# Transformer layer with conditioned layer norm, attention and feed-forward

A Trainium2 kernel in raw Bass, and a series of changes to it. Each change is traced through the code, then its result is given.

The layer runs in hand-synchronised blocks: the first turns the conditioning rows into scale and shift and splits weights into high and low float32r parts, the next does attention, the last the feed-forward part. Attention is a software pipeline of 64 steps `tau` per batch, 16 heads by 4 key tiles, in which `live` says which of the previous, current and next batches have work in the pass. TensorE forms scores for row maxima in `S`, shifted scores in `ST` and value products in `U`; ScalarE takes exponentials and empties banks, VectorE makes maxima and low parts, GpSimd normalises, and DMAs restack heads. Each head's `U` goes through `u_sb` into `halves`, where the two value halves are added and multiplied by the reciprocal sums. Within a block, order between engines comes from counting semaphores, whose thresholds in attention are computed from batch, head and tile.

## The inputs

The reference program's inputs, by name, type and shape:

~~~text
x: float32 [16, 512, 512]
cond_1024: float32 [16, 512]
L0_cond_ln1_w: float32 [512]
L0_cond_ln1_b: float32 [512]
L0_cond_ln2_w: float32 [512]
L0_cond_ln2_b: float32 [512]
L0_cond_wq: float32 [512, 512]
L0_cond_bq: float32 [512]
L0_cond_wk: float32 [512, 512]
L0_cond_bk: float32 [512]
L0_cond_wv: float32 [512, 512]
L0_cond_bv: float32 [512]
L0_cond_wo: float32 [512, 512]
L0_cond_bo: float32 [512]
L0_cond_wt_attn: float32 [512, 1024]
L0_cond_bt_attn: float32 [1024]
L0_cond_wt_ffn: float32 [512, 1024]
L0_cond_bt_ffn: float32 [1024]
L0_cond_w1: float32 [512, 2048]
L0_cond_b1: float32 [2048]
L0_cond_w2: float32 [2048, 512]
L0_cond_b2: float32 [512]
~~~

## The kernel

This version passes the check below. Parts that the changes do not touch are left out, as marked.

~~~python
from contextlib import ExitStack
import concourse.bass as bass
from concourse import mybir
ALU = mybir.AluOpType
ACT = mybir.ActivationFunctionType
AX = mybir.AxisListType
F32 = mybir.dt.float32
F32R = mybir.dt.float32r
P = 128
HI, LO = 0, 1
PASSES = [(HI, HI), (HI, LO), (LO, HI)]
Q_LO, Q_HI, K_HI, K_LO = range(4)
STACK_PARTS = [slice(Q_HI, K_HI + 1), slice(Q_LO, K_HI + 1, 2), slice(Q_HI, K_LO + 1, 2)]
EPS = 1e-5
DMA = 16
def r(ap):
    return ap.bitcast(F32R)
def wait(eng, sem, value):
    if isinstance(value, int) and value <= 0:
        return
    eng.wait_ge(sem, value)
def waits(eng, met, *pairs):
    for _, value in pairs:
        if not isinstance(value, int):
            eng.compute_val(value)
    eng.wait_ge(met, 1)
    for sem, value in pairs:
        wait(eng, sem, value)
def conditioned_layer(nc, x, cond, ln1_w, ln1_b, ln2_w, ln2_b, wq, bq, wk, bk, wv, bv, wo, bo,
                      wt_attn, bt_attn, wt_ffn, bt_ffn, w1, b1, w2, b2, attn_out, out):
    NB, T, D = x.shape
    F = w1.shape[1]
    HD = 32
    NH = D // HD
    TT = T // P
    KD = D // P
    KF = F // P
    HG = P // HD
    NG = NH // HG
    RING = 8
    SUB = 4
    VW = 2 * HD + 1
    SCALE = float(HD) ** -0.5
    assert TT == SUB and KD == SUB and NG == SUB and NH == 16 and T == 512 and D == 512
    VECS = [("ln1_w", ln1_w), ("ln1_b", ln1_b), ("ln2_w", ln2_w), ("ln2_b", ln2_b), ("bq", bq), ("bk", bk),
# ... lines 46 to 53 left out
    with ExitStack() as whole:
        def sb(ctx, name, shape):
            return ctx.enter_context(nc.sbuf_tensor(name, shape, F32))
        def sem(name):
            return whole.enter_context(nc.semaphore(name))
# ... lines 59 to 67 left out
        ps = [whole.enter_context(nc.psum_tensor(f"ps{i}", [P, 512], F32)) for i in range(8)]
# ... lines 69 to 83 left out
        with nc.Block() as block:
            @block.sync
            def _(sp):
                for name, v in VECS:
                    n = v.shape[0] // P
                    sp.dma_start(vec_rows[col[name]:col[name] + n, :],
                                 v.rearrange("(r c) -> r c", c=P)).then_inc(vec_landed, DMA)
                sp.dma_start(cond_rows[:], cond).then_inc(cond_landed, DMA)
                for n, w in (("k", wk), ("q", wq), ("v", wv), ("o", wo)):
                    sp.dma_start(w_raw[n][:], w.rearrange("(k p) n -> p k n", p=P)).then_inc(w_landed[n], DMA)
                sp.wait_ge(w_lo_done, 4)
            @block.gpsimd
            def _(pool):
                pool.memset(ident[:], 0.0).then_inc(ident_zero, 1)
                pool.wait_ge(ident_zero, 1)
                pool.affine_select(out=ident[:], in_=ident[:], compare_op=ALU.not_equal, fill=1.0, base=0,
                                   pattern=[[-1, P]], channel_multiplier=1).then_inc(ident_done, 1)
                pool.memset(minus_half[:], -0.5).then_inc(half_done, 1)
                pool.wait_ge(half_done, 1)
            @block.tensor
            def _(pe):
                pe.wait_ge(ident_done, 1)
                pe.wait_ge(vec_landed, DMA * len(VECS))
                pe.transpose(ps[0][:, 0:n_vec], vec_rows[:], ident[0:n_vec, 0:n_vec]).then_inc(vec_turned, 1)
                pe.wait_ge(cond_landed, DMA)
                for k in range(KD):
                    last = pe.transpose(ps[1][:, k * NB:(k + 1) * NB], cond_rows[:, k * P:(k + 1) * P],
                                        ident[0:NB, 0:NB])
                last.then_inc(cond_turned, 1)
                pe.wait_ge(condT_done, 1)
                pe.wait_ge(wt_landed, 2 * DMA)
                for i in range(2):
                    for m in range(2 * KD):
                        for k in range(KD):
                            last = pe.matmul(ps[2][:, (8 * i + m) * NB:(8 * i + m + 1) * NB],
                                             wt_raw[i][:, k, m * P:(m + 1) * P], condT[:, k, :],
                                             start=(k == 0), stop=(k == KD - 1))
                last.then_inc(mod_ready, 1)
            @block.scalar
            def _(act):
                for i, w in enumerate((wt_attn, wt_ffn)):
                    act.dma_start(wt_raw[i][:], w.rearrange("(k p) n -> p k n", p=P)).then_inc(wt_landed, DMA)
                for n in ("k", "q", "v", "o"):
                    act.wait_ge(w_landed[n], DMA)
                    act.activation(r(w_at[n][:, HI]), w_raw[n][:], ACT.Copy).then_inc(w_hi_done, 1)
            @block.vector
            def _(dve):
                dve.wait_ge(vec_turned, 1)
                dve.tensor_copy(vec[:], ps[0][:, 0:n_vec]).then_inc(vec_done, 1)
                dve.wait_ge(cond_turned, 1)
                dve.tensor_copy(condT[:].rearrange("p k b -> p (k b)"), ps[1][:, 0:KD * NB]).then_inc(condT_done, 1)
                for i, n in enumerate(("k", "q", "v", "o")):
                    dve.wait_ge(w_hi_done, i + 1)
                    dve.tensor_tensor(r(w_at[n][:, LO]), w_raw[n][:], w_at[n][:, HI], ALU.subtract).then_inc(w_lo_done, 1)
                dve.wait_ge(mod_ready, 1)
                dve.wait_ge(vec_done, 1)
                step = 0
                for i, (w_c, b_c, t_c) in enumerate(((col["ln1_w"], col["ln1_b"], col["bt_attn"]),
                                                    (col["ln2_w"], col["ln2_b"], col["bt_ffn"]))):
                    for f in range(KD):
                        shift_ps = ps[2][:, (8 * i + f) * NB:(8 * i + f + 1) * NB]
                        scale_ps = ps[2][:, (8 * i + KD + f) * NB:(8 * i + KD + f + 1) * NB]
                        dve.tensor_scalar(one_plus[:], scale_ps, vec[:, t_c + KD + f:t_c + KD + f + 1], 1.0,
                                          ALU.add, ALU.add).then_inc(mod_step, 1)
                        dve.wait_ge(mod_step, step + 1)
                        dve.tensor_scalar(mod[:, i, 0, f, :], one_plus[:], vec[:, w_c + f:w_c + f + 1], None,
                                          ALU.mult).then_inc(mod_step, 1)
                        dve.tensor_scalar(shift_part[:], one_plus[:], vec[:, b_c + f:b_c + f + 1],
                                          vec[:, t_c + f:t_c + f + 1], ALU.mult, ALU.add).then_inc(mod_step, 1)
                        dve.wait_ge(mod_step, step + 3)
                        dve.tensor_tensor(mod[:, i, 1, f, :], shift_part[:], shift_ps, ALU.add).then_inc(mod_step, 1)
                        step += 4
                        dve.wait_ge(mod_step, step)
# ... lines 157 to 165 left out
        halves = sb(part1, "halves", [P, 2, 2, T])
        recip_b = sb(part1, "recip_b", [P, T])
        rows = sb(part1, "rows", [P, T])
        sums = sb(part1, "sums", [HG * 16, T // 16])
        recips = sb(part1, "recips", [HG * 16, T // 16])
        attnT = sb(part1, "attnT", [P, 2, NG, T])
        xz = sb(part1, "xz", [P, TT, D])
        xt = sb(part1, "xt", [P, T])
        y_sb = sb(part1, "y_sb", [P, 2, D])
        neg_max = sb(part1, "neg_max", [P, 2, TT, 2])
        ST, S, G, TR, U = ps[0:2], ps[2:4], ps[4:6], ps[6], ps[7]
        def whole_slot(t):
            return [SUB * t + s for s in range(SUB)]
        UNITS = [("k", 0, 2, whole_slot(0)), ("q", 0, 2, whole_slot(1)), ("v", 0, 2, whole_slot(2)),
                 ("v", 0, 3, whole_slot(3)), ("k", 0, 3, whole_slot(4)), ("q", 0, 3, whole_slot(5)),
                 ("o", -1, 0, [24, 25, 26]), ("o", -1, 1, [27, 28, 29]), ("o", -1, 2, [30, 31, 32]),
                 ("o", -1, 3, [33, 34, 35]), ("k", 1, 0, whole_slot(9)), ("q", 1, 0, whole_slot(10)),
                 ("v", 1, 0, whole_slot(11)), ("k", 1, 1, whole_slot(12)), ("q", 1, 1, whole_slot(13)),
                 ("v", 1, 1, [56, 58, 60, 61])]
        EVACUATED_AT = {i: subs[-1] + 1 for i, (_, _, _, subs) in enumerate(UNITS)}
        EVACUATED_AT[13] = 53
        TURNS = sorted([(SUB * t + 1, "neg", (t + 2) // NH, (t + 2) % NH // 2) for t in range(0, NH, 2)]
                       + [(27, "x", 1, 0), (29, "x", 1, 1), (31, "x", 1, 2), (35, "x", 1, 3)])
        X_COPY_AT = {28: 0, 30: 1, 32: 2, 36: 3}
        ATTN_AT = {37: (0, 0), 49: (0, 1), 1: (-1, 2), 17: (-1, 3)}
        RECIP_AT = {23: (0, 0), 39: (0, 1), 55: (0, 2), 7: (-1, 3)}
        STACK_AT = {0: [(0, 7)], 10: [(0, 8)], 11: [(0, 9)], 13: [(0, 10)], 16: [(0, 11)],
                    26: [(0, 12)], 27: [(0, 13)], 29: [(0, 14)], 32: [(0, 15)],
                    45: [(1, 0)], 47: [(1, 1)], 48: [(1, 2)], 49: [(1, 3)],
                    57: [(1, 4)], 58: [(1, 5)], 60: [(1, 6)]}
        st_ready, exp_done, split_done, av_done = sem("st_ready"), sem("exp_done"), sem("split_done"), sem("av_done")
        s_ready, max_done = sem("s_ready"), sem("max_done")
        neg_turned, neg_copied = sem("neg_turned"), sem("neg_copied")
        neg_landed = [sem(f"neg_landed{i}") for i in range(2)]
        u_copied, halves_added, normed = sem("u_copied"), sem("halves_added"), sem("normed")
        halves_landed = [sem(f"halves_landed{i}") for i in range(2)]
        sum_landed = [sem(f"sum_landed{i}") for i in range(2)]
        recip_done, recip_row_landed, recip_b_landed = sem("recip_done"), sem("recip_row_landed"), sem("recip_b_landed")
        attn_hi, attn_lo = sem("attn_hi"), sem("attn_lo")
# ... lines 205 to 246 left out
        def passes(eng, one_pass):
# ... lines 248 to 253 left out
            one_pass(NB, {-1})
        def lagging(tau, lag):
            u = tau - lag
            return (0 if u >= 0 else -1), (u % 64) // SUB, u % SUB
        ones_done = sem("ones_done")
        with nc.Block() as block:
            @block.tensor
            def _(pe):
                pe.wait_ge(ones_done, 2)
                def project(b, i, part):
                    kind, rel, n, subs = UNITS[i]
                    bank, bb = G[i % 2], b + rel
# ... lines 266 to 276 left out
                    elif kind == "v":
                        half, tile = n // 2, 2 * (n % 2) + part // 2
                        o = bank[:, (part // 2) * 256:(part // 2) * 256 + 256]
                        for k in (2 * (part % 2), 2 * (part % 2) + 1):
                            for j, (a, c) in enumerate(PASSES):
                                last = pe.matmul(o, r(xnT[:, a, k, tile * P:(tile + 1) * P]),
                                                 r(w_at["v"][:, c, k, half * 256:half * 256 + 256]),
                                                 start=(k == 0 and j == 0), stop=(k == KD - 1 and j == 2))
                        if part == 3:
                            last.then_inc(v_ready, 1)
                    else:
                        for m in range(4 * part, 4 * part + 4):
                            g, j = m // 3, m % 3
                            a, c = PASSES[j]
                            if n == 0 and j == 0:
                                wait(pe, attn_lo, NG * bb + g + 1)
                            last = pe.matmul(bank[:], r(attnT[:, a, g, n * P:(n + 1) * P]),
                                             r(w_at["o"][:, c, g, :]), start=(m == 0), stop=(m == 11))
                        if part == 2:
                            last.then_inc(o_ready, 1)
                def attend(b, live, tau):
                    rel, h, kt = lagging(tau, 3)
                    if rel in live:
                        n = 64 * (b + rel) + SUB * h + kt
                        wait(pe, split_done, n + 1)
                        if kt == 0:
                            wait(pe, u_copied, NH * (b + rel) + h)
                        if kt == 0 and h % 8 == 0:
                            wait(pe, v_lo, 4 * (b + rel) + 2 + h // 4)
                        pe.matmul(U[0:VW, :], r(v_op[:, kt, h, :]), r(p_hi[:, kt, :]),
                                  start=(kt == 0), stop=False)
                        pe.matmul(U[0:VW, :], r(v_op[:, kt, h, :]), r(p_lo[:, kt, :]),
                                  start=False, stop=(kt == TT - 1)).then_inc(av_done, 1)
                def one_pass(b, live):
                    for tau in range(64):
                        t, s = tau // SUB, tau % SUB
                        if 0 in live:
                            n = 64 * b + tau
                            wait(pe, exp_done, n - 1)
                            if s == 0 and t % 2 == 0:
                                wait(pe, neg_landed[t // 2 % 2], DMA * (4 * b + t // 4 + 1))
                            pe.matmul(ST[tau % 2][:], r(stack[0:97, t % RING, 1, s * P:(s + 1) * P]),
                                      r(stack[0:97, t % RING, 0, :]), start=True, stop=True).then_inc(st_ready, 1)
                        rel, h = (t + 4) // NH, (t + 4) % NH
                        if rel in live:
                            m = 64 * (b + rel) + SUB * h + s
                            wait(pe, max_done, m - 1)
                            if s == 0:
                                wait(pe, stack_landed[h % RING], 3 * DMA * (2 * (b + rel) + h // RING + 1))
                            pe.matmul(S[tau % 2][:], r(stack[0:96, h % RING, 0, s * P:(s + 1) * P]),
                                      r(stack[0:96, h % RING, 1, :]), start=True, stop=True).then_inc(s_ready, 1)
                        if s == 2:
                            attend(b, live, tau)
                        for i, (_, rel, _, subs) in enumerate(UNITS):
                            if tau in subs and rel in live:
                                project(b, i, subs.index(tau))
                        for i, (at, kind, rel, n) in enumerate(TURNS):
                            if at != tau or rel not in live:
                                continue
                            if kind == "neg":
                                wait(pe, max_done, 64 * (b + rel) + 8 * n + 8)
                                wait(pe, *turn_bank_freed(b, i))
                                for q in range(TT):
                                    last = pe.transpose(TR[0:2, q * P:(q + 1) * P], neg_max[:, n % 2, q, :], ident[:])
                                last.then_inc(neg_turned, 1)
                            else:
                                wait(pe, z_done, TT * (b + rel + 1))
                                wait(pe, *turn_bank_freed(b, i))
                                for q in range(TT):
                                    last = pe.transpose(TR[:, q * P:(q + 1) * P], xz[:, q, n * P:(n + 1) * P], ident[:])
                                last.then_inc(x_turned, 1)
                        if s != 2:
                            attend(b, live, tau)
                passes(pe, one_pass)
            @block.scalar
            def _(act):
                def evacuate(b, i):
                    kind, rel, n, _ = UNITS[i]
                    bank, bb = G[i % 2], b + rel
                    if kind in "qk":
                        wait(act, qk_ready, unit_index(kind, bb, n) + 1)
                        if kind == "k":
                            for j in range(HG):
                                wait(act, stack_landed[(n + 1) % 2 * HG + j], 3 * DMA * (2 * bb + (n + 1) // 2))
                        part, bias = (K_HI, col["bk"]) if kind == "k" else (Q_HI, col["bq"])
                        act.activation(r(staging[:, part, :]), bank[:], ACT.Identity,
                                       bias=vec[:, bias + n:bias + n + 1]).then_inc(qk_hi, 1)
                    elif kind == "v":
                        wait(act, v_ready, 4 * bb + n + 1)
                        wait(act, av_done, 64 * bb - 32 if n < 2 else 64 * bb)
                        k, h = 2 * (n % 2), 8 * (n // 2)
                        act.activation(r(v_op[:, k:k + 2, h:h + 8, 0:HD]),
                                       bank[:].rearrange("p (k h e) -> p k h e", k=2, h=8), ACT.Copy).then_inc(v_hi, 1)
                    else:
                        wait(act, o_ready, 4 * bb + n + 1)
                        wait(act, y_stored[n % 2], DMA * (2 * bb + n // 2))
                        act.activation(y_sb[:, n % 2, :], bank[:], ACT.Copy).then_inc(y_copied, 1)
                def one_pass(b, live):
                    for tau in range(64):
                        t, s = tau // SUB, tau % SUB
                        if 0 in live:
                            n = 64 * b + tau
                            wait(act, st_ready, n + 1)
                            wait(act, av_done, n - 3)
                            act.activation(r(p_hi[:, tau % 4, :]), ST[tau % 2][:], ACT.Exp, scale=SCALE)
                        if s == 2:
                            rel, h = (0, t - 1) if t >= 1 else (-1, NH - 1)
                            if rel in live:
                                bb = b + rel
                                wait(act, av_done, 64 * bb + SUB * h + 4)
                                wait(act, halves_landed[h % 2], 2 * DMA * (8 * bb + h // 2))
                                wait(act, sum_landed[h % 2], DMA * (8 * bb + h // 2))
                                act.activation(u_sb[:, h % 2, :], U[0:VW, :], ACT.Copy).then_inc(u_copied, 1)
                        if 0 in live:
                            wait(act, split_done, n - 1)
                            act.activation(p_full[:, tau % 2, :], ST[tau % 2][:], ACT.Exp,
                                           scale=SCALE).then_inc(exp_done, 1)
                        for at, kind, rel, n in TURNS:
                            if kind == "neg" and at + 1 == tau and rel in live:
                                bb = b + rel
                                wait(act, neg_turned, 8 * bb + n + 1)
                                wait(act, neg_landed[n % 2], DMA * (4 * bb + n // 2))
                                p0 = 64 * (n % 2)
                                act.activation(r(rows[p0:p0 + 2, :]), TR[0:2, :], ACT.Copy).then_inc(neg_copied, 1)
                        if tau in X_COPY_AT and 1 in live:
                            f, bb = X_COPY_AT[tau], b + 1
                            wait(act, x_turned, KD * bb + f + 1)
                            wait(act, xn_lo, KD * bb + f)
                            act.activation(xt[:], TR[:], ACT.Identity, bias=mod[:, 0, 1, f, bass.ds(bb, 1)],
                                           scale=mod[:, 0, 0, f, bass.ds(bb, 1)]).then_inc(xt_copied, 1)
                        for i, (_, rel, _, _) in enumerate(UNITS):
                            if EVACUATED_AT[i] == tau and rel in live:
                                evacuate(b, i)
                        if tau in ATTN_AT and ATTN_AT[tau][0] in live:
                            rel, g = ATTN_AT[tau]
                            bb = b + rel
                            wait(act, normed, NG * bb + g + 1)
                            wait(act, o_ready, 4 * bb)
                            act.activation(r(attnT[:, HI, g, :]), halves[:, g % 2, 0, :], ACT.Identity,
                                           bias=vec[:, col["bv"] + g:col["bv"] + g + 1]).then_inc(attn_hi, 1)
                passes(act, one_pass)
            @block.vector
            def _(dve):
                dve.memset(v_op[:, :, :, 2 * HD:VW], 1.0).then_inc(ones_done, 1)
                dve.memset(stack[96:97, :, 1, :], 1.0).then_inc(ones_done, 1)
                def evacuate(b, i):
                    kind, rel, n, _ = UNITS[i]
                    bank, bb = G[i % 2], b + rel
                    if kind in "qk":
                        wait(dve, qk_hi, unit_index(kind, bb, n) + 1)
                        hi, lo, bias = (K_HI, K_LO, col["bk"]) if kind == "k" else (Q_HI, Q_LO, col["bq"])
                        dve.scalar_tensor_tensor(r(staging[:, lo, :]), bank[:], vec[:, bias + n:bias + n + 1],
                                                 staging[:, hi, :], ALU.add, ALU.subtract).then_inc(qk_lo, 1)
                    elif kind == "v":
                        wait(dve, v_hi, 4 * bb + n + 1)
                        k, h = 2 * (n % 2), 8 * (n // 2)
                        dve.tensor_tensor(r(v_op[:, k:k + 2, h:h + 8, HD:2 * HD]),
                                          bank[:].rearrange("p (k h e) -> p k h e", k=2, h=8),
                                          v_op[:, k:k + 2, h:h + 8, 0:HD], ALU.subtract).then_inc(v_lo, 1)
                def one_pass(b, live):
                    for tau in range(64):
                        t, s = tau // SUB, tau % SUB
                        for i, (_, rel, _, _) in enumerate(UNITS):
                            if EVACUATED_AT[i] + 1 == tau and rel in live:
                                evacuate(b, i)
                        rel, h = (t + 4) // NH, (t + 4) % NH
                        if rel in live:
                            bb = b + rel
                            wait(dve, s_ready, 64 * bb + SUB * h + s + 1)
                            if s == 0 and h % 2 == 0:
                                wait(dve, neg_turned, 8 * bb + h // 2 - 1)
                            dve.tensor_reduce(neg_max[:, h // 2 % 2, s, h % 2:h % 2 + 1], S[tau % 2][:], AX.X,
                                              ALU.max, negate=True).then_inc(max_done, 1)
                        rel, h, kt = lagging(tau, 1)
                        if rel in live:
                            n = 64 * (b + rel) + SUB * h + kt
                            wait(dve, exp_done, n + 1)
                            dve.tensor_tensor(r(p_lo[:, kt, :]), p_full[:, kt % 2, :], p_hi[:, kt, :],
                                              ALU.subtract).then_inc(split_done, 1)
                        if 1 in live and tau in (8, 10, 12, 14):
                            i = (tau - 8) // 2
                            wait(dve, x_landed, DMA * (b + 2))
                            wait(dve, mv_done, TT * (b + 1))
                            dve.bn_stats(stats[:, i, :], xz[:, i, :]).then_inc(stats_done, 1)
                        if 1 in live and tau in (9, 11, 13, 15):
                            i = (tau - 9) // 2
                            waits(dve, half_done, (stats_done, TT * (b + 1) + i + 1),
                                  (z_done, TT * (b + 1)))
                            dve.bn_aggr(mean_var[:, i, :], stats[:, i, :]).then_inc(mv_done, 1)
# ... lines 466 to 475 left out
                        if tau in RECIP_AT and RECIP_AT[tau][0] in live:
                            rel, g = RECIP_AT[tau]
                            bb = b + rel
                            for i in range(2):
                                wait(dve, sum_landed[i], DMA * (8 * bb + 2 * g + 2))
                            wait(dve, recip_row_landed, DMA * (NG * bb + g))
                            dve.reciprocal(recips[:], sums[:]).then_inc(recip_done, 1)
                        if tau - 1 in ATTN_AT and ATTN_AT[tau - 1][0] in live:
                            rel, g = ATTN_AT[tau - 1]
                            bb = b + rel
                            wait(dve, attn_hi, NG * bb + g + 1)
                            dve.scalar_tensor_tensor(r(attnT[:, LO, g, :]), halves[:, g % 2, 0, :],
                                                     vec[:, col["bv"] + g:col["bv"] + g + 1], attnT[:, HI, g, :],
                                                     ALU.add, ALU.subtract).then_inc(attn_lo, 1)
                passes(dve, one_pass)
            @block.gpsimd
            def _(pool):
                def normalise(bb, g):
                    waits(pool, half_done, (recip_done, NG * bb + g + 1))
                    pool.dma_start(rows[32:32 + HG, :], recips[:]).then_inc(recip_row_landed, DMA)
                    waits(pool, half_done, (recip_row_landed, DMA * (NG * bb + g + 1)))
                    for j in range(HG):
                        pool.dma_start(recip_b[HD * j:HD * (j + 1), :],
                                       rows[32 + j:33 + j, :].unsqueeze(1).broadcast_to([1, HD, T])
                                       ).then_inc(recip_b_landed, DMA)
                    for i in range(2):
                        wait(pool, halves_landed[i], 2 * DMA * (8 * bb + 2 * g + 2))
                    a = halves[:, g % 2, 0, :]
                    pool.tensor_tensor(a, a, halves[:, g % 2, 1, :], ALU.add).then_inc(halves_added, 1)
                    wait(pool, halves_added, NG * bb + g + 1)
                    wait(pool, recip_b_landed, HG * DMA * (NG * bb + g + 1))
                    pool.tensor_tensor(a, a, recip_b[:], ALU.mult).then_inc(normed, 1)
                def one_pass(b, live):
                    if -1 in live:
                        normalise(b - 1, 3)
                    if 1 in live:
                        bb = b + 1
                        waits(pool, half_done, (mv_done, TT * (bb + 1)))
                        pool.tensor_scalar(neg_mean[:], mean_var[:, :, 0], -1.0, 0.0, ALU.mult, ALU.add).then_inc(moments_done, 1)
                        pool.tensor_scalar(var_eps[:], mean_var[:, :, 1], EPS, 1.0, ALU.add, ALU.mult).then_inc(moments_done, 1)
                        wait(pool, moments_done, 2 * (bb + 1))
                        pool.tensor_tensor(rstd[:], var_eps[:], minus_half[:], ALU.pow).then_inc(rstd_done, 1)
                        waits(pool, half_done, (rstd_done, bb + 1))
                        for i in range(TT):
                            pool.tensor_scalar(xz[:, i, :], xz[:, i, :], neg_mean[:, i:i + 1], rstd[:, i:i + 1],
                                               ALU.add, ALU.mult).then_inc(z_done, 1)
                    if 0 in live:
                        for g in range(3):
                            normalise(b, g)
                passes(pool, one_pass)
            @block.sync
            def _(sp):
                def one_pass(b, live):
                    for tau in range(64):
                        t, s = tau // SUB, tau % SUB
                        if tau == 0 and 1 in live:
                            waits(sp, half_done, (x_turned, KD * (b + 1)))
                            sp.dma_start(xz[:], x_v[bass.ds(b + 1, 1)].rearrange("o p t d -> (o p) t d")
                                         ).then_inc(x_landed, DMA)
                        for rel, h in STACK_AT.get(tau, ()):
                            if rel not in live:
                                continue
                            bb, g, j = b + rel, h // HG, h % HG
                            waits(sp, half_done, (qk_lo, 2 * KD * bb + 2 * g + 2),
                                  (st_ready, 64 * bb + SUB * (h - RING) + 4))
                            for i, parts in enumerate(STACK_PARTS):
                                sp.dma_start(stack[HD * i:HD * (i + 1), h % RING, :, :],
                                             staging[HD * j:HD * (j + 1), parts, :]).then_inc(stack_landed[h % RING], DMA)
                        if s == 0:
                            rel, h = (0, t - 2) if t >= 2 else (-1, t + NH - 2)
                            if rel in live:
                                bb, j = b + rel, h % HG
                                waits(sp, half_done, (u_copied, NH * bb + h + 1),
                                      (recip_done, NG * bb + h // HG))
                                sp.dma_start(sums[16 * j:16 * j + 16, :], u_sb[2 * HD:VW, h % 2, :]
                                             ).then_inc(sum_landed[h % 2], DMA)
                                g = h // HG
                                if j == 0:
                                    waits(sp, half_done, (attn_lo, NG * bb + g - 1))
                                for c in range(2):
                                    sp.dma_start(halves[HD * j:HD * (j + 1), g % 2, c, :],
                                                 u_sb[HD * c:HD * (c + 1), h % 2, :]).then_inc(halves_landed[h % 2], DMA)
                        for at, kind, rel, n in TURNS:
                            if kind == "neg" and at + 2 == tau and rel in live:
                                bb, p0 = b + rel, 64 * (n % 2)
                                wait(sp, neg_copied, 8 * bb + n + 1)
                                h = 2 * n % RING
                                sp.dma_start(stack[96:97, h:h + 2, 0, :], rows[p0:p0 + 2, :]
                                             ).then_inc(neg_landed[n % 2], DMA)
                        for i, (kind, rel, n, _) in enumerate(UNITS):
                            if kind == "o" and EVACUATED_AT[i] + 1 == tau and rel in live:
                                bb = b + rel
                                waits(sp, half_done, (y_copied, 4 * bb + n + 1))
                                sp.dma_start(y_v[bass.ds(bb, 1), :, n, :].rearrange("o p d -> (o p) d"),
                                             y_sb[:, n % 2, :]).then_inc(y_stored[n % 2], DMA)
                passes(sp, one_pass)
                for i in range(2):
                    sp.wait_ge(y_stored[i], DMA * 2 * NB)
        part1.close()
# ... lines 575 to 583 left out
        PIECES = []
# ... lines 585 to 592 left out
        with nc.Block() as block:
            @block.sync
            def _(sp):
                for i, (src, _, shape) in enumerate(PIECES):
                    wait(sp, fw_lo, i - 1)
                    sp.dma_start(shape(raw[i % 2][:]), src).then_inc(fw_landed[i % 2], DMA)
            @block.scalar
            def _(act):
                for i, (_, dst, shape) in enumerate(PIECES):
                    act.wait_ge(fw_landed[i % 2], DMA * (i // 2 + 1))
                    act.activation(r(dst[HI]), shape(raw[i % 2][:]), ACT.Copy).then_inc(fw_hi, 1)
            @block.vector
            def _(dve):
                for i, (_, dst, shape) in enumerate(PIECES):
                    dve.wait_ge(fw_hi, i + 1)
                    dve.tensor_tensor(r(dst[LO]), shape(raw[i % 2][:]), dst[HI], ALU.subtract).then_inc(fw_lo, 1)
                dve.wait_ge(fw_lo, len(PIECES))
# ... lines 610 to 618 left out
        ACC, HB, TB = ps[0:4], ps[4:6], ps[6:8]
        TURN_AT = {8: 0, 9: 1, 10: 2, 11: 3}
# ... lines 621 to 636 left out
        with nc.Block() as block:
            @block.tensor
            def _(pe):
                def one_pass(b, par, live):
                    for c in range(KF):
                        if 0 in live:
                            wait(pe, gelu_done, KF * b + c - 1)
                            for k in range(KD):
                                if c == 0:
                                    wait(pe, fn_lo, KD * b + k + 1)
                                for j, (a, d) in enumerate(PASSES):
                                    last = pe.matmul(HB[c % 2][:], r(w1_sb[:, a, k, c * P:(c + 1) * P]),
                                                     r(fnT[:, par, d, k, :]), start=(k == 0 and j == 0),
                                                     stop=(k == KD - 1 and j == 2))
                            last.then_inc(h_ready, 1)
                        rel, cc = (0, c - 1) if c else (-1, KF - 1)
                        if rel in live:
                            bb = b + rel
                            wait(pe, hid_lo, KF * bb + cc + 1)
                            for q in range(TT):
                                if cc == 0:
                                    wait(pe, acc_read, TT * bb)
                                for j, (a, d) in enumerate(PASSES):
                                    last = pe.matmul(ACC[q][:], r(hid[:, cc % 2, a, q * P:(q + 1) * P]),
                                                     r(w2_sb[:, d, cc, :]), start=(cc == 0 and j == 0),
                                                     stop=(cc == KF - 1 and j == 2))
                            last.then_inc(down_done, 1)
                        if c in TURN_AT and 1 in live:
                            f, bb = TURN_AT[c], b + 1
                            wait(pe, fz_done, TT * (bb + 1))
                            wait(pe, ft_copied, KD * bb + f - 1)
                            for q in range(TT):
                                last = pe.transpose(TB[f % 2][:, q * P:(q + 1) * P], yz[:, q, f * P:(f + 1) * P], ident[:])
                            last.then_inc(f_turned, 1)
                ffn_passes(pe, one_pass)
            @block.scalar
            def _(act):
                def one_pass(b, par, live):
                    for c in range(KF):
                        if 0 in live:
                            wait(act, h_ready, KF * b + c + 1)
                            wait(act, hid_lo, KF * b + c - 1)
                            act.activation(hid_full[:, c % 2, :], HB[c % 2][:], ACT.Gelu,
                                           bias=vec[:, col["b1"] + c:col["b1"] + c + 1]).then_inc(gelu_done, 1)
                        if c in TURN_AT and 1 in live:
                            f, bb = TURN_AT[c], b + 1
                            wait(act, f_turned, KD * bb + f + 1)
                            wait(act, fn_lo, KD * bb + f)
                            act.activation(ft[:], TB[f % 2][:], ACT.Identity, bias=mod[:, 1, 1, f, bass.ds(bb, 1)],
                                           scale=mod[:, 1, 0, f, bass.ds(bb, 1)]).then_inc(ft_copied, 1)
                ffn_passes(act, one_pass)
            @block.vector
            def _(dve):
                def one_pass(b, par, live):
                    for c in range(KF):
# ... lines 692 to 704 left out
                        if c in (4, 5, 6, 7) and 1 in live:
# ... lines 706 to 708 left out
                            dve.bn_stats(stats[:, i, :], res[:, 1 - par, i, :]).then_inc(fstats_done, 1)
                            waits(dve, half_done, (fstats_done, TT * bb + i + 1),
                                  (fz_done, TT * bb))
                            dve.bn_aggr(mean_var[:, i, :], stats[:, i, :]).then_inc(fmv_done, 1)
# ... lines 713 to 722 left out
            def _(pool):
                pool.wait_ge(bias_landed, 2 * DMA)
                def one_pass(b, par, live):
                    if 1 not in live:
                        return
                    bb, o = b + 1, 1 - par
                    wait(pool, in_landed[o], DMA * (bb + 2 - o))
                    for i in range(TT):
                        pool.tensor_tensor(res[:, o, i, :], res[:, o, i, :], yz[:, i, :], ALU.add).then_inc(summed, 1)
                    for i in range(TT):
                        wait(pool, summed, TT * bb + i + 1)
                        pool.tensor_tensor(res[:, o, i, :], res[:, o, i, :], bo_b[:], ALU.add).then_inc(res_done, 1)
                    waits(pool, half_done, (fmv_done, TT * (bb + 1)))
                    pool.tensor_scalar(neg_mean[:], mean_var[:, :, 0], -1.0, 0.0, ALU.mult, ALU.add).then_inc(fmoments_done, 1)
                    pool.tensor_scalar(var_eps[:], mean_var[:, :, 1], EPS, 1.0, ALU.add, ALU.mult).then_inc(fmoments_done, 1)
                    wait(pool, fmoments_done, 2 * (bb + 1))
                    pool.tensor_tensor(rstd[:], var_eps[:], minus_half[:], ALU.pow).then_inc(frstd_done, 1)
                    waits(pool, half_done, (frstd_done, bb + 1))
                    for i in range(TT):
                        pool.tensor_scalar(yz[:, i, :], res[:, o, i, :], neg_mean[:, i:i + 1], rstd[:, i:i + 1],
                                           ALU.add, ALU.mult).then_inc(fz_done, 1)
                    for i in range(TT):
                        pool.tensor_tensor(res[:, o, i, :], res[:, o, i, :], b2_b[:], ALU.add).then_inc(b2_added, 1)
                ffn_passes(pool, one_pass)
            @block.sync
            def _(sp):
                sp.dma_start(bo_b[:], bo.rearrange("(a d) -> a d", a=1).partition_broadcast(P)).then_inc(bias_landed, DMA)
                sp.dma_start(b2_b[:], b2.rearrange("(a d) -> a d", a=1).partition_broadcast(P)).then_inc(bias_landed, DMA)
                def one_pass(b, par, live):
                    if -1 in live:
                        bb = b - 1
                        for q in range(TT):
                            waits(sp, half_done, (acc_read, TT * bb + q + 1))
                            sp.dma_start(out_v[bass.ds(bb, 1), :, q, :].rearrange("o p d -> (o p) d"),
                                         res[:, 1 - par, q, :]).then_inc(out_stored[1 - par], DMA)
                    if 1 in live:
                        bb, o = b + 1, 1 - par
                        waits(sp, half_done, (out_stored[o], TT * DMA // 2 * (bb - o)),
                              (f_turned, KD * bb))
                        sp.dma_start(res[:, o], x_v[bass.ds(bb, 1)].rearrange("o p t d -> (o p) t d")).then_inc(in_landed[o], DMA)
                        sp.dma_start(yz[:], y_v[bass.ds(bb, 1)].rearrange("o p t d -> (o p) t d")).then_inc(in_landed[o], DMA)
                ffn_passes(sp, one_pass)
                for i in range(2):
                    sp.wait_ge(out_stored[i], TT * DMA * NB // 2)
        part2.close()
_INS = ["x", "cond_1024"] + ["L0_cond_" + n for n in (
    "ln1_w", "ln1_b", "ln2_w", "ln2_b", "wq", "bq", "wk", "bk", "wv", "bv", "wo", "bo",
    "wt_attn", "bt_attn", "wt_ffn", "bt_ffn", "w1", "b1", "w2", "b2")]
def kernel(**inputs):
# ... lines 772 to 777 left out
    for name in _INS:
        a = _np.ascontiguousarray(inputs[name])
        arrays[f"in_{name}_dram"] = a
        args.append(nc.dram_tensor(f"in_{name}_dram", a.shape, _mybir.dt.from_np(a.dtype), kind="ExternalInput").ap())
    shape = arrays["in_x_dram"].shape
    args.append(nc.dram_tensor("attn_out_dram", shape, _mybir.dt.float32, kind="Internal").ap())
    args.append(nc.dram_tensor("out_0_dram", shape, _mybir.dt.float32, kind="ExternalOutput").ap())
# ... lines 785 to 788 left out
~~~

## The check

Each version is built for the chip and then run in the instruction-level simulator with its race detector on. The run must end, and the outputs must be finite and agree with the reference within bounds. A version can fail by a data race (a PSUM bank conflict among them), a semaphore race, a deadlock, NaN or inf, wrong values, a read of memory that it has not written, or a refusal by the build. The simulator fills memory that was never written with NaN and refuses most reads of bytes that still belong to an earlier tile.

## Change 1, to the kernel above

~~~diff
--- before.py
+++ after.py
@@ -391,6 +391,17 @@
                             wait(act, split_done, n - 1)
                             act.activation(p_full[:, tau % 2, :], ST[tau % 2][:], ACT.Exp,
                                            scale=SCALE).then_inc(exp_done, 1)
+                        if s == 0:
+                            rel, h = (0, t - 2) if t >= 2 else (-1, t + NH - 2)
+                            if rel in live:
+                                bb, g = b + rel, h // HG
+                                wait(act, u_copied, NH * bb + h + 1)
+                                if h % HG == 0:
+                                    wait(act, attn_lo, NG * bb + g - 1)
+                                j = h % HG
+                                for c in range(2):
+                                    act.dma_start(halves[HD * j:HD * (j + 1), g % 2, c, :],
+                                                  u_sb[HD * c:HD * (c + 1), h % 2, :]).then_inc(halves_landed[h % 2], DMA)
                         for at, kind, rel, n in TURNS:
                             if kind == "neg" and at + 1 == tau and rel in live:
                                 bb = b + rel
@@ -549,12 +560,6 @@
                                       (recip_done, NG * bb + h // HG))
                                 sp.dma_start(sums[16 * j:16 * j + 16, :], u_sb[2 * HD:VW, h % 2, :]
                                              ).then_inc(sum_landed[h % 2], DMA)
-                                g = h // HG
-                                if j == 0:
-                                    waits(sp, half_done, (attn_lo, NG * bb + g - 1))
-                                for c in range(2):
-                                    sp.dma_start(halves[HD * j:HD * (j + 1), g % 2, c, :],
-                                                 u_sb[HD * c:HD * (c + 1), h % 2, :]).then_inc(halves_landed[h % 2], DMA)
                         for at, kind, rel, n in TURNS:
                             if kind == "neg" and at + 2 == tau and rel in live:
                                 bb, p0 = b + rel, 64 * (n % 2)
~~~

The change moves the two `halves` copies of each head from the sync queue to the scalar queue, issued after the second exponential when `s == 0`. Two things are to be checked: whether every wait on `u_copied`, `attn_lo` and `halves_landed` in the scalar queue's order can be met by work already able to run, and whether each `halves` slot is rewritten only after its last reader finishes.

ScalarE copies head `h = t - 2` out of `U` at tau 4t - 2, and the new DMAs stand at tau 4t, so `wait(act, u_copied, NH * bb + h + 1)` asks for an earlier item of the same queue. The `attn_lo` wait falls at taus 8, 24, 40 and 56 and counts group g - 2. Those groups finish through `ATTN_AT` at 1, 17, 37 and 49 on ScalarE and one tau later on VectorE, whose step 38 needs nothing from ScalarE later than tau 37. The `U` copy of head h at tau 4h + 6 wants the `halves_landed` pairs through head h - 2, issued at tau 4h. Every wait looks backwards.

Slot `g % 2` is read by two GpSimd `tensor_tensor` calls, then by the `attn_hi` activation, then by the `attn_lo` subtraction. They are chained by `halves_added`, `normed` and `attn_hi`. Threshold `NG * bb + g - 1` is reached when group g - 2, the slot's last user, has made its `attn_lo`. Heads j = 1 to 3 issue behind that wait on the same queue. `u_sb[:, h % 2, :]` is rewritten only after `halves_landed` and `sum_landed`.

Verdict: it passes the check.

Result: the version passed the check.

## Change 2, to the kernel above

~~~diff
--- before.py
+++ after.py
@@ -325,8 +325,6 @@
                                 wait(pe, stack_landed[h % RING], 3 * DMA * (2 * (b + rel) + h // RING + 1))
                             pe.matmul(S[tau % 2][:], r(stack[0:96, h % RING, 0, s * P:(s + 1) * P]),
                                       r(stack[0:96, h % RING, 1, :]), start=True, stop=True).then_inc(s_ready, 1)
-                        if s == 2:
-                            attend(b, live, tau)
                         for i, (_, rel, _, subs) in enumerate(UNITS):
                             if tau in subs and rel in live:
                                 project(b, i, subs.index(tau))
@@ -345,8 +343,20 @@
                                 for q in range(TT):
                                     last = pe.transpose(TR[:, q * P:(q + 1) * P], xz[:, q, n * P:(n + 1) * P], ident[:])
                                 last.then_inc(x_turned, 1)
-                        if s != 2:
-                            attend(b, live, tau)
+                        rel, h, kt = lagging(tau, 3)
+                        if rel in live:
+                            n = 64 * (b + rel) + SUB * h + kt
+                            wait(pe, split_done, n + 1)
+                            if kt == 0:
+                                wait(pe, u_copied, NH * (b + rel) + h)
+                            if kt == 0 and h % 8 == 0:
+                                wait(pe, v_lo, 4 * (b + rel) + 2 + h // 4)
+                            pe.matmul(U[0:VW, :], r(v_op[:, kt, h, :]), r(p_hi[:, n_ring(kt), :]),
+                                      start=(kt == 0), stop=False)
+                            pe.matmul(U[0:VW, :], r(v_op[:, kt, h, :]), r(p_lo[:, n_ring(kt), :]),
+                                      start=False, stop=(kt == TT - 1)).then_inc(av_done, 1)
+                def n_ring(kt):
+                    return kt
                 passes(pe, one_pass)
             @block.scalar
             def _(act):
~~~

The change puts the attention-value matmuls at the end of every `tau`, written inline with an `n_ring` helper, and leaves `attend` defined but uncalled. Two things are to be checked: whether the `av_done` count that the scalar engine awaits at `s == 2` is reachable with `project` issued first, and whether `n_ring` is bound when called and picks the slots of `p_hi` and `p_lo` written for that tile.

At tau 4t + 2 ScalarE awaits `64 * bb + SUB * h + 4` with h = t - 1, so tile 4t - 1 must be multiplied. `lagging(tau, 3)` gives TensorE that tile in the same tau. TensorE's score matmul there needs `exp_done` only through tau 4t, and `split_done` for the tile comes from VectorE's step 4t. `TURNS` holds odd values of `at`, so `project` alone now comes first. The `attnT` it reads at 24 to 35 was finished at 17 and 18; the unit opened at 30 takes `G[0]` from one emptied at 27. The tile has `kt` 3, so its block skips the `u_copied` wait, which falls at 4t + 3. The count is reachable.

`def n_ring(kt)` executes before `passes(pe, one_pass)` calls the closure, so the name is bound. It returns `kt`. ScalarE writes `p_hi[:, tau % 4, :]`, and tile `tau` has `kt = tau % 4`; VectorE writes `p_lo[:, kt, :]`. Both operands come from that tile's slots, and `wait(act, av_done, n - 3)` keeps them until tile n - 4 is multiplied.

Verdict: it passes the check.

Result: the version passed the check.

## Change 3, on top of change 1

~~~diff
--- before.py
+++ after.py
@@ -502,9 +502,9 @@
             @block.gpsimd
             def _(pool):
                 def normalise(bb, g):
-                    waits(pool, half_done, (recip_done, NG * bb + g + 1))
+                    wait(pool, recip_done, NG * bb + g + 1)
                     pool.dma_start(rows[32:32 + HG, :], recips[:]).then_inc(recip_row_landed, DMA)
-                    waits(pool, half_done, (recip_row_landed, DMA * (NG * bb + g + 1)))
+                    wait(pool, recip_row_landed, DMA * (NG * bb + g + 1))
                     for j in range(HG):
                         pool.dma_start(recip_b[HD * j:HD * (j + 1), :],
                                        rows[32 + j:33 + j, :].unsqueeze(1).broadcast_to([1, HD, T])
~~~

The change replaces two `waits` calls in `normalise` with plain `wait` calls on `recip_done` and `recip_row_landed`, dropping the `compute_val` step and the `half_done` wait. Two things are to be checked: whether each pass-dependent threshold is still evaluated correctly on the gpsimd queue, and whether `recips` and `rows[32:32 + HG, :]` are each fully written before the `dma_start` that reads them.

`waits` calls `eng.compute_val(value)` for a threshold that is not an int, then `eng.wait_ge(met, 1)`, then `wait`. `wait` hands the same expression to `eng.wait_ge` itself. `normalise` already does this with the same `bb` in `wait(pool, halves_added, NG * bb + g + 1)`. `half_done` was raised by `pool.memset(minus_half[:], -0.5)` and awaited by GpSimd in the first block, so the dropped wait was already met and ordered nothing. Both thresholds keep their values.

VectorE makes reciprocals at taus 7, 23, 39 and 55, for group 3 of the previous batch and then 0, 1 and 2, the order of the `normalise` calls. Increment `NG * bb + g + 1` thus belongs to the group being read, and the next reciprocal waits on `recip_row_landed`. The row DMA adds 16, and GpSimd awaits the total before going on, so one is in flight; the full 16 means landed (the Trainium skill, "DMA: Bandwidth & Descriptors"). The next write of `rows[32:32 + HG, :]` follows the `recip_b_landed` wait for its four readers.

Verdict: it passes the check.

Result: the version passed the check.
